# A change to a kernel

A Trainium2 kernel in raw Bass. Each change is traced through the code before it is run; then its result is given, and at the end why.

## The inputs

From the reference program:

~~~python
kernel_name = 'mk_macaron_d2_jaxref_r8_3030d6'
~~~

The reference program's inputs, by name, type and shape:

~~~text
L0_attn_x: float32 [4, 256, 256]
L0_attn_wq: float32 [256, 256]
L0_attn_wk: float32 [256, 256]
L0_attn_wv: float32 [256, 256]
L0_attn_tau: float32 [1]
L0_attn_nu: float32 [1]
L0_ffn_gate_w: float32 [16, 256]
L0_ffn_expert_gate_up: float32 [16, 352, 256]
L0_ffn_expert_down: float32 [16, 256, 176]
L0_ffn_shared_gate_up: float32 [1408, 256]
L0_ffn_shared_down: float32 [256, 704]
L0_ffn_shared_gate_vec: float32 [1, 256]
L1_attn_in_proj_w: float32 [512, 256]
L1_attn_gate_proj_w: float32 [512, 256]
L1_attn_out_proj_w: float32 [256, 512]
L1_attn_conv_w: float32 [512, 4]
L1_attn_conv_b: float32 [512]
L1_attn_dt_w: float32 [8, 64]
L1_attn_dt_b: float32 [8]
L1_attn_A_log: float32 [8, 64]
L1_attn_Bp: float32 [8, 64]
L1_attn_Cp: float32 [8, 64]
L1_attn_Dp: float32 [8, 64]
L1_ffn_gate_weight: float32 [32, 256]
L1_ffn_gate_up_proj: float32 [32, 192, 256]
L1_ffn_down_proj: float32 [32, 256, 96]
~~~

## The kernel

This version passes the check below. Parts that the changes do not touch are left out, as marked.

~~~python
from contextlib import ExitStack
import concourse.bass as bass
from concourse import mybir
F32 = mybir.dt.float32
F16 = mybir.dt.float16
I32 = mybir.dt.int32
ALU = mybir.AluOpType
ACT = mybir.ActivationFunctionType
AX = mybir.AxisListType
ds = bass.ds
P = 128
B, T, D = 4, 256, 256
TILES = B * T // P
KC = D // P
HALVES = 2
HT = TILES // HALVES
HN = HT * P
EPS = 1e-5
E0, K0, I0, SI0 = 16, 4, 176, 704
E1, K1, I1 = 32, 8, 96
KEEP = 0.8
EP = 32
PARTS = 3
NCH0 = -(-(E0 * I0 + SI0) // P)
NCH1 = E1 * I1 // P
CW = 2 * KC * P + D
HEADS, HD = 16, 16
INNER, TAPS, SHEADS = 512, 4, 8
CC = INNER // P
WCH0 = NCH0 + KC * 3 * D // CW
WCH1 = NCH1 + (KC * 2 * INNER + CC * D) // CW
SLOTS = 4
NV = TAPS + 5
W_SCALE = 256.0
C_SCALE = 4096.0
BIG = 3.0e38
FFN_STAGES = (0, 2, 3, 5)
ATTN_STAGE, SSM_STAGE = 1, 4
PASSES = len(FFN_STAGES) * HALVES
NCH = [NCH0] * 4 + [NCH1] * 4
BASE = [sum(NCH[:r]) for r in range(PASSES)]
LAG = 2
SEL_CUT = 12
PRE = -1
GAPS = {PRE: 9, 1: 7, 2: 7, 5: 8, 6: 8}
def make_plan():
    plan = {}
    lns = []
    def put(r, c, name, arg, pos="B"):
        plan.setdefault((r, c), []).append((name, arg, pos))
    def ln(s, h, r, c):
        n = len(lns)
        lns.append((s, h))
        put(r, c, "ln_stats", n)
        put(r, c, "ln_pow", n)
        put(r, c + 1, "ln_xn", n)
        put(r, c + 2, "ln_turn", n)
        put(r, c + 3, "ln_hi", n, "A")
        put(r, c + 3, "ln_lo", n)
        return c + 4
    def route(q, r, c):
        put(r, c, "logits", q)
        put(r, c, "route_top", q)
        put(r, c, "route_exp", q)
        if q >= 4:
            c += 1
            put(r, c, "route_keep", q)
        put(r, c + 1, "route_weights", q)
        put(r, c + 2, "route_parts", q)
        put(r, c + 3, "c_turn", q)
        put(r, c + 3, "c_copy", q)
    def attn(h, r):
        for t in range(4):
            n = 4 * h + t
            put(r, 6 + t, "qkv", n)
            put(r, 7 + t, "qkv_copy", n, "A")
            put(r, 7 + t, "qkv_square", n)
            put(r, 8 + t, "qkv_sum", n)
            if t % 2:
                put(r, 9 + t - (t == 3), "qkv_norm", n // 2)
            put(r, 10 + t, "qkv_scale", n)
            put(r, 11 + t, "qkv_hi", n)
            put(r, 11 + t, "k_lo", n)
            put(r, 11 + t, "q_lo", n)
            put(r, 12 + t, "qk_turn", n)
            put(r, 13 + t, "q_copy", n, "A")
            put(r, 13 + t, "k_copy", n)
        for i in range(8):
            n = 16 * h + 2 * i
            c = 17 + i
            put(r, c, "scores", n, "A")
            put(r, c, "p_exp", n, "A")
            put(r, c, "p_lo", n)
            put(r, c, "scores", n + 1)
            put(r, c, "p_exp", n + 1)
            put(r, c + 1, "p_lo", n + 1, "A")
            put(r, c + 1, "pv", n)
            put(r, c + 1, "pv", n + 1)
            put(r, c + 1, "o_copy", n // 2)
            if i % 4 == 3:
                put(r, c + 1, "o_add", 2 * h + i // 4)
        return 25
    def ssm(h, r):
        for cc in range(CC):
            n = CC * h + cc
            put(r, 6 + cc, "proj", n)
            put(r, 8 + cc, "x_tanh", n, "A")
            put(r, 8 + cc, "x_silu", n)
            put(r, 9 + cc, "z", n)
        for cc in range(CC):
            n = CC * h + cc
            put(r, 7 + cc, "x_pad", n, "A")
            put(r, 7 + cc, "g_tanh", n)
            put(r, 7 + cc, "x_conv", n)
        put(r, 13, "sp_arg", h)
        put(r, 13, "sp_exp", h)
        put(r, 14, "sp_one", h)
        put(r, 14, "sp_ln", h)
        put(r, 15, "sp_dt", h)
        put(r, 15, "x_skip", CC * h)
        for cc in range(CC):
            n = CC * h + cc
            put(r, 16 + cc, "dt_spread", n, "A")
            put(r, 16 + cc, "decay", n)
            put(r, 17 + cc, "y", n)
            put(r, 17 + cc, "y_hi", n)
            put(r, 17 + cc, "y_lo", n)
            if cc + 1 < CC:
                put(r, 17 + cc, "x_skip", n + 1)
            put(r, 18 + cc, "out_proj", n)
        for cc in range(CC):
            put(r, 16 + cc, "scan", CC * h + cc)
        put(r, 22, "ssm_add", h)
        return 22
    route(0, PRE, ln(0, 0, PRE, 0))
    route(1, 0, ln(0, 1, 0, 4))
    for h, r in ((0, 1), (1, 2)):
        put(r, 1, "ffn_add", r - 1)
        ln(1, h, r, 2 - (h == 0) * 0)
        c = attn(h, r)
        route(2 + h, r, ln(2, h, r, c))
    put(3, 1, "ffn_add", 2)
    route(4, 3, ln(3, 0, 3, 4))
    put(4, 1, "ffn_add", 3)
    route(5, 4, ln(3, 1, 4, 4))
    for h, r in ((0, 5), (1, 6)):
        put(r, 1, "ffn_add", r - 1)
        ln(4, h, r, 2)
        c = ssm(h, r)
        route(6 + h, r, ln(5, h, r, c))
    put(7, 1, "ffn_add", 6)
    return plan, lns
def build(nc, x_in, w0_in, w1_in, rw_in, sel0_in, sel1_in, const_in, tau_in, nu_in, vec_in,
          dtw_in, dtb_in, head_in, out):
    plan, lns = make_plan()
    ctx = ExitStack()
    with ctx:
        def sb(name, shape, dt=F32):
            return ctx.enter_context(nc.sbuf_tensor(name, shape, dt))
        def sem(name):
            return ctx.enter_context(nc.semaphore(name))
        x = sb("x", [P, TILES, D])
        whi = sb("whi", [P, WCH0 * CW], F16)
        wlo = sb("wlo", [P, WCH0 * CW], F16)
        stage = sb("stage", [P, SLOTS, CW])
        sel = sb("sel", [PARTS * EP, NCH0 * P], F16)
        xn = sb("xn", [P, HT, D])
        xhi = sb("xhi", [P, KC, HALVES * HN], F16)
        xlo = sb("xlo", [P, KC, HALVES * HN], F16)
        const = sb("const", [P, 2 * P])
        ident = const[:, 0:P]
        tri = const[:, P:2 * P]
# ... lines 173 to 181 left out
        rstd = sb("rstd", [P, HT])
        logits = sb("logits", [P, HT, EP])
        replaced = sb("replaced", [P, HT, EP])
        picked = sb("picked", [P, HT, EP])
# ... lines 186 to 205 left out
        SCR = 12384
        scr = sb("scr", [P, SCR])
        at = [0]
        def carve(n32):
            at[0] += n32
            assert at[0] <= SCR, at[0]
            return scr[:, at[0] - n32:at[0]]
        VW = 2 * (HD + 1)
        raw01 = carve(2 * 3 * D)
# ... lines 215 to 226 left out
        more = carve(2 * 768)
        raw = [(raw01 if t < 2 else more)[:, 3 * D * (t % 2):3 * D * (t % 2 + 1)] for t in range(4)]
        def part4(k, off):
            two = (parts if k < 2 else more)[:, off:off + 768].bitcast(F16)
            return two.rearrange("p (b h c) -> p b h c", b=2, h=2)[:, k % 2, :, :]
        phi = [part4(k, 0) for k in range(4)]
        plo = [part4(k, 768) for k in range(4)]
        onum = carve(2 * HEADS * (HD + 1)).rearrange("p (t h c) -> p t h c", t=2, c=HD + 1)
        ss = sb("ss", [P, 2, 48])
# ... lines 236 to 240 left out
        ntau = sb("ntau", [P, 1])
        at[0] = 0
        vec = sb("vec", [P, CC, NV])
        dtw = sb("dtw", [P, CC, SHEADS])
# ... lines 245 to 253 left out
        decay = carve(HN)
# ... lines 255 to 261 left out
        DT = 0
        ps = ctx.enter_context(nc.psum_tensor("ps", [P, 8, 512], F32))
        G_BANK, U_BANK, F_BANK, ACC = 0, 1, 2, 3
# ... lines 265 to 269 left out
        consts_loaded, small_loaded, sel_loaded = sem("consts_loaded"), sem("small_loaded"), sem("sel_loaded")
        stage_loaded = [sem(f"stage_loaded{k}") for k in range(SLOTS)]
        sel1_loaded = [sem(f"sel1_loaded{k}") for k in range(2)]
# ... lines 273 to 275 left out
        dve_step, pool_step = sem("dve_step"), sem("pool_step")
# ... lines 277 to 279 left out
        cparts_ready, c_turned, cT_ready = sem("cparts_ready"), sem("c_turned"), sem("cT_ready")
# ... lines 281 to 285 left out
        qkv_ready, raw_done, sq_done, ss_done = sem("qkv_ready"), sem("raw_done"), sem("sq_done"), sem("ss_done")
# ... lines 287 to 298 left out
        def added(s):
            return s + 1 + (s >= ATTN_STAGE)
        def stage_of(r):
            return FFN_STAGES[r // 2]
        def ln_of(s, h):
            return lns.index((s, h)) + 1
        def run(chunk, piece, down=None):
            waiting = []
            for r in range(PRE, PASSES):
                n = NCH[r] if r >= 0 else 0
                c = 0
                while c < n + GAPS.get(r, 0) or (r == PASSES - 1 and waiting):
                    quiet = 0
                    while c >= 4 and c % 4 == 0 and c + 4 * quiet + 4 <= n and \
                            not any((r, c + 4 * quiet + k) in plan for k in range(4)):
                        quiet += 1
                    if quiet > 1:
# ... lines 316 to 320 left out
                        c += 4 * quiet
                        waiting = [(r, c - 2), (r, c - 1)] if down else []
                        continue
                    def side(pos):
                        for name, arg, where in plan.get((r, c), ()):
                            if where == pos:
                                piece(name, arg)
# ... lines 328 to 330 left out
                    else:
                        side("A")
                    if down and (c >= n or len(waiting) > LAG) and waiting:
                        a, b = waiting.pop(0)
                        down(a, b, b % 4)
                    if not down and c >= n and waiting:
                        waiting.pop(0)
                    if not down and len(waiting) > LAG:
                        waiting.pop(0)
                    side("B")
# ... lines 341 to 343 left out
        def _(sp_):
# ... lines 345 to 347 left out
            def load(src, k):
                sp_.dma_start(stage[:, k, :], src).then_inc(stage_loaded[k], 16)
            sp_.dma_start(const[:, :], const_in).then_inc(consts_loaded, 16)
            sp_.dma_start(rw[:, :], rw_in).then_inc(consts_loaded, 16)
            for g in range(SLOTS):
                load(w0_in[g], g)
                if g == 0:
                    sp_.dma_start(sel[:, 0:NCH0 * P], sel0_in).then_inc(sel_loaded, 16)
                    sp_.dma_start(x[:, HT:TILES, :], xv[:, HT:TILES, :]).then_inc(x_loaded[1], 16)
            with sp_.Fori(1, NCH0 // SLOTS) as i:
# ... lines 358 to 368 left out
            with sp_.Fori(0, WCH1 // SLOTS) as i:
                for k in range(SLOTS):
                    sp_.wait_ge(w_split, i * SLOTS + (WCH0 + k - SLOTS + 1))
                    load(w1_in[ds(i * SLOTS + k, 1), :, :].rearrange("a p n -> (a p) n"), (WCH0 + k) % SLOTS)
            for k, (a, b) in enumerate(((0, SEL_CUT), (SEL_CUT, NCH1))):
                sp_.wait_ge(up_ready, BASE[3] + b)
                sp_.dma_start(sel[:, a * P:b * P], sel1_in[:, a * P:b * P]).then_inc(sel1_loaded[k], 16)
            sp_.wait_ge(x_added[1], added(ATTN_STAGE))
            sp_.dma_start(heads, head_in).then_inc(heads_loaded, 16)
# ... lines 378 to 383 left out
        SPLIT_AHEAD, SPLIT_BEHIND = 2, 3
        def splits(r, c, k):
            if r == PRE:
                return [(c, c, 0, c)] if c < SPLIT_AHEAD else []
            if r == 0:
                k = k + SPLIT_AHEAD
                return [(c + SPLIT_AHEAD, c + SPLIT_AHEAD, c + (k // 4 * 4 - k + SPLIT_AHEAD), k % 4)]
            if r == 3 and (not isinstance(c, int) or c >= SPLIT_BEHIND):
                k = k - SPLIT_BEHIND + WCH0
                return [(c - SPLIT_BEHIND, c + (WCH0 - SPLIT_BEHIND), c - SPLIT_BEHIND + WCH0 - k % 4, k % 4)]
            if r == 4 and isinstance(c, int) and c < SPLIT_BEHIND + WCH1 - NCH0:
                j = NCH0 - SPLIT_BEHIND + c
                return [(j, WCH0 + j, (WCH0 + j) // 4 * 4, (WCH0 + j) % 4)]
            return []
        @block.gpsimd
        def _(pool):
# ... lines 400 to 408 left out
            pool.wait_ge(pool_consts, 4)
            def split(j, g, k):
                pool.wait_ge(w_scaled, g * 2 + 2)
                pool.tensor_tensor(wlo[:, ds(j * CW, CW)], stage[:, k, :], whi[:, ds(j * CW, CW)],
                                   ALU.subtract).then_inc(w_split, 1)
            def chunk(r, c, k, side):
                side("A")
                pool.wait_ge(hi_done, c + (BASE[r] + 1))
                pool.tensor_tensor(hlo[:, k, :], hid[:, k % 2, :], hhi[:, k, :], ALU.subtract).then_inc(lo_done, 1)
                for j, g, _, slot in splits(r, c, k):
                    split(j, g, slot)
            def piece(name, n):
                if name == "ln_pow":
                    pool.wait_ge(ln_var, HT * (n + 1))
                    pool.tensor_scalar(rstd[:, :], meanvar[:, :, 1], EPS, 1.0, ALU.add, ALU.mult)\
                        .then_inc(pool_step, 1)
                    pool.wait_ge(pool_step, n + 1)
                    pool.tensor_tensor(rstd[:, :], rstd[:, :], minus_half[:, :], ALU.pow).then_inc(ln_rstd, 1)
                elif name == "qkv_square":
                    pool.wait_ge(raw_done, n + 1)
                    if n:
                        pool.wait_ge(ss_done, n)
                    pool.tensor_tensor(squares, raw[n % 4], raw[n % 4], ALU.mult).then_inc(sq_done, 1)
                elif name == "qkv_scale":
                    pool.wait_ge(rnorm_done, n // 2 + 1)
                    v = raw[n % 4].rearrange("p (h d) -> p h d", d=HD)
                    w = rnorm[:, n // 2 % 2, 48 * (n % 2):48 * (n % 2) + 48].unsqueeze(2).to_broadcast([P, 48, HD])
                    pool.tensor_tensor(v, v, w, ALU.mult).then_inc(scaled, 1)
                elif name == "q_lo":
                    pool.wait_ge(qkv_his, n + 1)
                    src = raw[n % 4][:, 0:D].rearrange("p (h d) -> p h d", d=HD)\
                        .unsqueeze(2).to_broadcast([P, HEADS, 2, HD])
                    pool.tensor_tensor(q4[:, n % 2, :, 2:4, :], src, q4[:, n % 2, :, 0:2, :], ALU.subtract)\
                        .then_inc(q_los, 1)
                elif name == "p_lo":
                    pool.wait_ge(p_his, n + 1)
                    pool.tensor_tensor(plo[n % 4], prob[:, n % 2, :, :], phi[n % 4], ALU.subtract).then_inc(p_los, 1)
                elif name == "x_skip":
                    pool.wait_ge(xs_done, n + 1)
                    pool.wait_ge(dt_done, n // CC + 1)
                    if n:
                        pool.wait_ge(y_done, n)
                    pool.wait_ge(dve_consts, 2)
                    pool.tensor_scalar(skip, xs[:, n % CC, :], vec[:, n % CC, 8:9], 1.0, ALU.mult, ALU.mult)\
                        .then_inc(skip_done, 1)
                elif name == "y_lo":
                    pool.wait_ge(chi_done, n + 1)
                    pool.tensor_tensor(clo[:, n % 2, :], comb, chi[:, n % 2, :], ALU.subtract).then_inc(clo_done, 1)
                elif name == "ln_stats" and n == 0:
                    for j in range(SPLIT_AHEAD):
                        split(j, j, j)
            chunk.eng = pool
            run(chunk, piece)
        @block.scalar
        def _(act):
            act.wait_ge(consts_loaded, 32)
            act.copy(ident16[:, :], ident).then_inc(act_consts, 1)
            def chunk(r, c, k, side):
                act.wait_ge(gate_ready, c + (BASE[r] + 1))
                if not (isinstance(c, int) and BASE[r] + c < 2):
                    act.wait_ge(act_done, c + (BASE[r] - 1))
                act.activation(gtanh[:, k % 2, :], ps[:, G_BANK, :], ACT.Tanh, scale=0.5 / W_SCALE)\
                    .then_inc(tanh_done, 1)
                side("A")
                act.wait_ge(h_ready, c + (BASE[r] + 1))
                if not (isinstance(c, int) and BASE[r] + c < 4):
                    act.wait_ge(down_done, c + (BASE[r] - 3))
                act.activation(hhi[:, k, :], hid[:, k % 2, :], ACT.Copy).then_inc(hi_done, 1)
            def piece(name, n):
                if name == "ln_hi":
                    h = lns[n][1]
                    act.wait_ge(ln_turned, HT * (n + 1))
                    act.activation(xhi[:, :, HN * h:HN * (h + 1)], ps[:, S0:S0 + 2, :], ACT.Copy).then_inc(x_hi, 1)
                elif name == "route_exp":
                    args = n if n < 4 else 2 * n - 4
                    act.wait_ge(exp_in, args + 1)
                    if n < 4:
                        act.activation(expd[:, :, 0:E0], below[:, :, 0:E0], ACT.Exp).then_inc(exp_out, 1)
                        act.activation(sgate[:, :, :], logits[:, :, E0:E0 + 1], ACT.Tanh, scale=0.5)\
                            .then_inc(exp_out, 1)
                    else:
                        act.activation(exp8[:, :, :], below8[:, :, :], ACT.Exp).then_inc(exp_out, 1)
                        act.wait_ge(exp_in, args + 2)
                        act.activation(expd[:, :, :], below[:, :, :], ACT.Exp).then_inc(exp_out, 1)
                elif name == "c_copy":
                    act.wait_ge(c_turned, n + 1)
                    act.activation(cT[:, n % 2, :], ps[0:PARTS * EP, S2, 0:HN // 2].bitcast(F16), ACT.Copy)\
                        .then_inc(cT_ready, 1)
                elif name == "qkv_copy":
                    act.wait_ge(qkv_ready, n + 1)
                    if n >= 4:
                        act.wait_ge(x_added[0], added(ATTN_STAGE))
                    act.activation(raw[n % 4], flat[:, S0 * 512:S0 * 512 + 3 * D], ACT.Copy).then_inc(raw_done, 1)
                elif name == "qkv_hi":
                    act.wait_ge(scaled, n + 1)
                    if n >= 2:
                        act.wait_ge(qk_turned, n - 1)
                    for m, dst in enumerate((q4[:, n % 2, :, 0:2, :], k4[:, n % 2, :, 0:3:2, :])):
                        src = raw[n % 4][:, m * D:(m + 1) * D].rearrange("p (h d) -> p h d", d=HD)\
                            .unsqueeze(2).to_broadcast([P, HEADS, 2, HD])
                        act.activation(dst, src, ACT.Copy)
                    act.activation(vaug[:, n % 4, :, 0:HD], raw[n % 4][:, 2 * D:3 * D].rearrange("p (h d) -> p h d", d=HD),
                                   ACT.Copy).then_inc(qkv_his, 1)
                elif name == "q_copy":
                    act.wait_ge(qk_turned, n + 1)
                    act.activation(q4T[:, n // 2 % 2, :, P * (n % 2):P * (n % 2) + P],
                                   ps[:, S0, :].bitcast(F16).rearrange("p (r n) -> p r n", n=P), ACT.Copy)\
                        .then_inc(q_copied, 1)
                elif name == "p_exp":
# ... lines 518 to 527 left out
                    act.activation(phi[n % 4], prob[:, n % 2, :, :], ACT.Copy).then_inc(p_his, 1)
                elif name == "x_pad":
                    act.wait_ge(proj_ready, n + 1)
                    if n >= 2:
# ... lines 532 to 537 left out
                    act.activation(conv[:, n % 2, :].rearrange("p (s n) -> p s n", s=2), xpad[:, n % 2, :, 0:T],
                                   ACT.Identity, bias=vec[:, n % CC, TAPS:TAPS + 1], scale=vec[:, n % CC, 0:1])\
                        .then_inc(tap0_done, 1)
                elif name == "g_tanh":
                    act.wait_ge(g_ready, n + 1)
                    act.activation(gt[:, n % CC, :], ps[:, S1, :], ACT.Tanh, scale=0.5 / W_SCALE).then_inc(gtanh_done, 1)
                elif name == "x_tanh":
                    act.wait_ge(conv_done, 3 * (n + 1))
                    if n:
                        act.wait_ge(xs_done, n)
                    act.activation(ctanh, conv[:, n % 2, :], ACT.Tanh, scale=0.5).then_inc(ctanh_done, 1)
                elif name == "sp_exp":
                    act.wait_ge(nabs_done, n + 1)
                    act.activation(sp[0:SHEADS, 3, :], sp[0:SHEADS, 2, :], ACT.Exp).then_inc(e_done, 1)
                elif name == "sp_ln":
                    act.wait_ge(one_done, n + 1)
                    act.activation(sp[0:SHEADS, 5, :], sp[0:SHEADS, 4, :], ACT.Ln).then_inc(ln_done, 1)
                elif name == "decay":
                    act.wait_ge(dt_ready, n + 1)
                    if n % CC:
                        act.wait_ge(scan_done, n)
                    act.activation(decay, ps[:, S2, :], ACT.Exp, scale=nega[:, n % CC:n % CC + 1]).then_inc(decay_done, 1)
                elif name == "y_hi":
                    act.wait_ge(comb_done, n + 1)
                    if n >= 2:
                        act.wait_ge(outp_done, n - 1)
                    act.activation(chi[:, n % 2, :], comb, ACT.Copy).then_inc(chi_done, 1)
                elif name == "sp_arg" and n == 0:
                    pass
                elif name == "ffn_add" and n == 0:
                    act.wait_ge(small_loaded, 16 * 5)
                    act.activation(nega[:, :], vec[:, :, TAPS + 1], ACT.Exp).then_inc(act_consts, 1)
            chunk.eng = act
            run(chunk, piece)
        @block.tensor
        def _(pe):
            pe.wait_ge(consts_loaded, 32)
            pe.wait_ge(act_consts, 1)
            pe.wait_ge(pool_consts, 4)
            pe.wait_ge(rw_split, 3)
            def chunk(r, c, k, side):
                t0 = HN * (r % 2)
                if isinstance(c, int) and c == 0:
                    pe.wait_ge(x_lo, ln_of(stage_of(r), r % 2))
                    pe.wait_ge(cT_ready, r + 1)
                    if r < 4:
                        pe.wait_ge(sel_loaded, 16)
                    else:
                        for part in sel1_loaded:
                            pe.wait_ge(part, 16)
                if r in (0, 4):
                    pe.wait_ge(w_split, c + ((WCH0 if r else 0) + 1))
                first = isinstance(c, int) and BASE[r] + c == 0
                for part, bank, free in ((0, G_BANK, act_done), (1, U_BANK, h_ready)):
                    if not first:
                        pe.wait_ge(free, c + BASE[r])
                    n = 0
                    for kc in range(KC):
                        off = c * CW + (part * KC + kc) * P
                        for w, a in ((whi, xhi), (whi, xlo), (wlo, xhi)):
                            mm = pe.matmul(ps[:, bank, :], w[:, ds(off, P)], a[:, kc, t0:t0 + HN],
                                           start=(n == 0), stop=(n == 3 * KC - 1))
                            n += 1
                    if part == 0:
                        mm.then_inc(gate_ready, 1)
                side("A")
                pe.matmul(ps[:, F_BANK, :], sel[:, ds(c * P, P)], cT[:, r % 2, :], start=True, stop=True)\
                    .then_inc(up_ready, 1)
            def down(r, c, k):
                if isinstance(c, int) and c == 0:
                    if r:
                        pe.wait_ge(x_added[(r - 1) % 2], added(stage_of(r - 1)))
                    for b in range(2):
                        pe.matmul(ps[:, ACC + b, :], zero16[:, :], xhi[:, 0, 0:HN] if r % 2 == 0 else xhi[:, 0, HN:2 * HN],
                                  start=True, stop=False, skip_group_check=True)
                pe.wait_ge(lo_done, c + (BASE[r] + 1))
                off = c * CW + 2 * KC * P
                last = isinstance(c, int) and c == NCH[r] - 1
                for i in range(HT):
                    for a, w in ((hhi, whi), (hhi, wlo), (hlo, whi)):
                        mm = pe.matmul(acc[:, i, :], a[:, k, i * P:(i + 1) * P], w[:, ds(off, D)],
                                       start=False, stop=last, skip_group_check=True)
                mm.then_inc(down_done, 1)
            def piece(name, n):
                if name == "ln_turn":
                    if n:
                        pe.wait_ge(x_lo, n)
                    for i in range(HT):
                        pe.wait_ge(ln_xn, HT * n + i + 1)
                        for kc in range(KC):
                            mm = pe.transpose(ps[:, S0 + kc, i * P:(i + 1) * P], xn[:, i, kc * P:(kc + 1) * P], ident)
                        mm.then_inc(ln_turned, 1)
                elif name == "logits":
                    h, kind = n % 2, n // 4
                    pe.wait_ge(x_lo, ln_of(stage_of(n), h))
                    if n:
                        pe.wait_ge(cT_ready, n)
                    for i in range(HT):
                        t = HN * h + i * P
# ... lines 637 to 644 left out
                    mm.then_inc(logits_ready, 1)
                elif name == "c_turn":
                    pe.wait_ge(cparts_ready, 3 * (n + 1))
                    for i in range(HT):
                        mm = pe.transpose(ps[0:PARTS * EP, S2, i * P // 2:(i + 1) * P // 2].bitcast(F16),
                                          cparts[:, i, :], ident16[:, :])
                    mm.then_inc(c_turned, 1)
                elif name == "qkv":
                    pe.wait_ge(x_lo, ln_of(ATTN_STAGE, n // 4))
                    pe.wait_ge(w_split, WCH0)
# ... lines 655 to 664 left out
                    mm.then_inc(qkv_ready, 1)
                elif name == "qk_turn":
                    pe.wait_ge(k_los, n + 1)
                    pe.wait_ge(q_los, n + 1)
# ... lines 669 to 677 left out
                elif name == "scores":
                    pe.wait_ge(q_copied, n // 16 * 4 + 4)
                    pe.wait_ge(k_copied, n // 16 * 4 + 4)
                    if n:
                        pe.wait_ge(p_exped, n)
                    else:
                        pe.wait_ge(dve_consts, 1)
                    b, p = n // 8 % 2, n % 8
# ... lines 686 to 696 left out
                elif name == "pv":
                    pe.wait_ge(p_los, n + 1)
                    if n % 2 == 0 and n:
                        pe.wait_ge(o_copied, n // 2)
                    b = n // 8 % 2
                    for j in range(2):
                        head = 2 * (n % 8) + j
                        for qb in range(2):
                            o = (qb * 4 + head % 4) * VW
                            terms = [(a, kb) for kb in range(qb + 1) for a in (phi, plo)]
                            for m, (a, kb) in enumerate(terms):
                                col = qb * P if kb == 0 else T
                                mm = pe.matmul(ps[:, S2, o:o + VW], a[n % 4][:, j, col:col + P],
                                               vaug[:, 2 * b + kb, head, :], start=(m == 0), stop=(m == len(terms) - 1))
                    mm.then_inc(pv_done, 1)
                elif name == "proj":
                    h, cc = n // CC, n % CC
                    if cc == 0:
                        pe.wait_ge(x_lo, ln_of(SSM_STAGE, h))
                        pe.wait_ge(w_split, WCH0 + WCH1)
                    else:
                        pe.wait_ge(xpad_done, n)
                        pe.wait_ge(gtanh_done, n)
                    for part, done in ((0, proj_ready), (1, g_ready)):
                        k = 0
                        for kc in range(KC):
                            off = NCH1 * CW + kc * 2 * INNER + part * INNER + cc * P
                            for w, a in ((whi, xhi), (whi, xlo), (wlo, xhi)):
                                mm = pe.matmul(ps[:, S0 + part, :], w[:, off:off + P], a[:, kc, HN * h:HN * (h + 1)],
                                               start=(k == 0), stop=(k == 3 * KC - 1))
                                k += 1
                        mm.then_inc(done, 1)
                elif name == "z":
# ... lines 730 to 733 left out
                    if cc == CC - 1:
                        mm.then_inc(z_ready, 1)
                elif name == "dt_spread":
                    cc = n % CC
                    pe.wait_ge(dt_done, n // CC + 1)
# ... lines 739 to 742 left out
                    pe.matmul(ps[:, S2, :], heads[:, cc, :], sp[0:SHEADS, DT, :], start=True, stop=True)\
                        .then_inc(dt_ready, 1)
                elif name == "out_proj":
                    cc = n % CC
                    if cc == 0:
# ... lines 748 to 760 left out
        def _(dve):
            count = [0]
            def step(ins):
                count[0] += 1
                ins.then_inc(dve_step, 1)
                dve.wait_ge(dve_step, count[0])
            def bc(a, n):
                return a.unsqueeze(2).to_broadcast([P, HT, n])
            def split(r, j, g, quarter, k):
                if r == 0 or r == PRE:
                    i = quarter if isinstance(quarter, int) else None
                dve.wait_ge(stage_loaded[k], quarter * 4 + 16)
                if r in (3, 4):
                    dve.wait_ge(down_done, j + (BASE[3] + 1))
                dve.tensor_scalar(whi[:, ds(j * CW, CW)], stage[:, k, :], W_SCALE, None, ALU.mult).then_inc(w_scaled, 1)
                dve.tensor_scalar(stage[:, k, :], stage[:, k, :], W_SCALE, None, ALU.mult).then_inc(w_scaled, 1)
            def chunk(r, c, k, side):
# ... lines 778 to 780 left out
                dve.wait_ge(tanh_done, c + (base + 1))
                if not (isinstance(c, int) and base + c < 2):
                    dve.wait_ge(lo_done, c + (base - 1))
                dve.scalar_tensor_tensor(out=a, in0=gtanh[:, k % 2, :], scalar=1.0, in1=ps[:, G_BANK, :],
                                         op0=ALU.add, op1=ALU.mult).then_inc(act_done, 1)
                dve.wait_ge(act_done, c + (base + 1))
                dve.wait_ge(up_ready, c + (base + 1))
                dve.tensor_tensor(a, a, ps[:, F_BANK, :], ALU.mult).then_inc(fac_done, 1)
                dve.wait_ge(fac_done, c + (base + 1))
                dve.scalar_tensor_tensor(out=a, in0=a, scalar=0.5 / (W_SCALE * W_SCALE * C_SCALE), in1=ps[:, U_BANK, :],
                                         op0=ALU.mult, op1=ALU.mult).then_inc(h_ready, 1)
                for j, g, quarter, slot in splits(r, c, k):
                    split(r, j, g, quarter, slot)
            def add_to_x(bank, h, scale):
                for b in range(2):
                    xb = x[:, HT * h + 2 * b:HT * h + 2 * b + 2, :].rearrange("p t c -> p (t c)")
                    ins = dve.scalar_tensor_tensor(out=xb, in0=ps[:, bank + b, :], scalar=scale, in1=xb,
                                                   op0=ALU.mult, op1=ALU.add)
                ins.then_inc(x_added[h], 1)
            def ffn_add(r):
                dve.wait_ge(down_done, BASE[r] + NCH[r])
                add_to_x(ACC, r % 2, 0.5 / W_SCALE)
            def piece(name, n):
                if name == "ln_stats":
                    s, h = lns[n]
                    if n == 0:
                        for j in range(SPLIT_AHEAD):
                            split(PRE, j, j, 0, j)
                    if s == 0:
                        dve.wait_ge(x_loaded[h], 16)
                    else:
                        dve.wait_ge(x_added[h], added(s - 1))
                    for i in range(HT):
                        ins = dve.bn_stats(stats[:, i, :], x[:, HT * h + i, :])
                    step(ins)
                    for i in range(HT):
                        dve.bn_aggr(meanvar[:, i, :], stats[:, i, :]).then_inc(ln_var, 1)
                elif name == "ln_xn":
                    s, h = lns[n]
                    dve.wait_ge(ln_var, HT * (n + 1))
                    dve.wait_ge(ln_rstd, n + 1)
                    if n:
                        dve.wait_ge(ln_turned, HT * n)
                    for i in range(HT):
                        dve.tensor_scalar(xn[:, i, :], x[:, HT * h + i, :], meanvar[:, i, 0:1], rstd[:, i:i + 1],
                                          ALU.subtract, ALU.mult).then_inc(ln_xn, 1)
                elif name == "ln_lo":
                    h = lns[n][1]
                    dve.wait_ge(x_hi, n + 1)
                    half = slice(HN * h, HN * (h + 1))
                    dve.tensor_tensor(xlo[:, :, half], ps[:, S0:S0 + 2, :], xhi[:, :, half], ALU.subtract)\
                        .then_inc(x_lo, 1)
                elif name == "route_top":
                    e = E0 if n < 4 else E1
                    dve.wait_ge(pool_consts, 4)
                    dve.wait_ge(logits_ready, n + 1)
                    step(dve.tensor_scalar(logits[:, :, :], ps[:, S2, 0:HT * EP].rearrange("p (t e) -> p t e", e=EP),
                                           1.0 / W_SCALE, None, ALU.mult))
                    for i in range(HT):
                        ins = dve.max(top8[:, i, :], logits[:, i, 0:e])
                    step(ins)
                    if n >= 4:
                        dve.tensor_tensor(below8[:, :, :], top8[:, :, :], top8[:, :, 0:1].to_broadcast([P, HT, 8]),
                                          ALU.subtract).then_inc(exp_in, 1)
                    dve.tensor_tensor(below[:, :, 0:e], logits[:, :, 0:e], top8[:, :, 0:1].to_broadcast([P, HT, e]),
                                      ALU.subtract).then_inc(exp_in, 1)
                    if n < 4:
                        dve.tensor_copy(to_replace[:, :, 0:K0], top8[:, :, 0:K0])
                        step(dve.memset(to_replace[:, :, K0:8], BIG))
                elif name == "route_keep":
                    dve.wait_ge(exp_out, 2 * n + 1)
                    step(dve.tensor_reduce(esum[:, :], exp8[:, :, :], AX.X, ALU.add))
                    step(dve.reciprocal(erec[:, :], esum[:, :]))
                    step(dve.tensor_tensor(exp8[:, :, :], exp8[:, :, :], bc(erec[:, :], 8), ALU.mult))
                    dve.memset(active[:, :, 0:1], 1.0)
                    for i in range(HT):
                        ins = dve.tensor_tensor_scan(cum8[:, i, :], ones8[:, :], exp8[:, i, :], 0.0, ALU.mult, ALU.add)
# ... lines 858 to 862 left out
                elif name == "route_weights":
                    e = E0 if n < 4 else E1
                    for i in range(HT):
                        ins = dve.match_replace(replaced[:, i, 0:e], to_replace[:, i, :], logits[:, i, 0:e], -BIG)
                    step(ins)
                    step(dve.tensor_tensor(picked[:, :, 0:e], replaced[:, :, 0:e], logits[:, :, 0:e], ALU.not_equal))
                    dve.wait_ge(exp_out, 2 * n + 2)
                    step(dve.tensor_tensor(picked[:, :, 0:e], picked[:, :, 0:e], expd[:, :, 0:e], ALU.mult))
# ... lines 871 to 877 left out
                elif name == "route_parts":
                    if n:
                        dve.wait_ge(c_turned, n)
                    for k in range(PARTS):
                        part = cparts[:, :, k * EP:(k + 1) * EP]
                        dve.tensor_copy(part, combine[:, :, :]).then_inc(cparts_ready, 1)
                        dve.wait_ge(cparts_ready, 3 * n + k + 1)
                        if k < PARTS - 1:
                            step(dve.tensor_tensor(combine[:, :, :], combine[:, :, :], part, ALU.subtract))
                elif name == "ffn_add":
                    ffn_add(n)
# ... lines 889 to 895 left out
                    if n == 4:
# ... lines 897 to 901 left out
                        dve.tensor_scalar(vec[:, :, TAPS + 2], vec[:, :, TAPS + 2], 0.5, None, ALU.mult)\
                            .then_inc(dve_consts, 1)
                elif name == "qkv_sum":
                    dve.wait_ge(sq_done, n + 1)
                    dve.tensor_reduce(ss[:, n % 2, :], squares.rearrange("p (h d) -> p h d", d=HD), AX.X, ALU.add)\
                        .then_inc(ss_done, 1)
                elif name == "qkv_norm":
                    dve.wait_ge(ss_done, 2 * n + 2)
                    s = ss[:, :, :].rearrange("p t h -> p (t h)")
# ... lines 911 to 923 left out
                    dve.tensor_scalar(q, q, tau[:, 0:1], None, ALU.mult).then_inc(rnorm_done, 1)
                elif name == "k_lo":
                    dve.wait_ge(qkv_his, n + 1)
                    src = raw[n % 4][:, D:2 * D].rearrange("p (h d) -> p h d", d=HD)\
                        .unsqueeze(2).to_broadcast([P, HEADS, 2, HD])
                    dve.tensor_tensor(k4[:, n % 2, :, 1:4:2, :], src, k4[:, n % 2, :, 0:3:2, :], ALU.subtract)
                    dve.tensor_tensor(vaug[:, n % 4, :, HD + 1:2 * HD + 1],
                                      raw[n % 4][:, 2 * D:3 * D].rearrange("p (h d) -> p h d", d=HD),
                                      vaug[:, n % 4, :, 0:HD], ALU.subtract).then_inc(k_los, 1)
                elif name == "k_copy":
                    dve.wait_ge(qk_turned, n + 1)
                    dve.tensor_copy(k4T[:, n // 2 % 2, :, P * (n % 2):P * (n % 2) + P],
# ... lines 936 to 1017 left out
def lay_out(i):
# ... lines 1019 to 1021 left out
    def chunks(gate, up, down, n):
        res = np.zeros((n, P, CW), f)
        for part, w in ((0, gate), (1, up)):
            res[:, :, part * D:(part + 1) * D] = \
                w.reshape(KC, P, n, P).transpose(2, 1, 0, 3).reshape(n, P, KC * P)
        res[:, :, 2 * D:] = down.reshape(n, P, D)
        return res
    def per_partition(w):
        return w.reshape(KC, P, -1).transpose(1, 0, 2).reshape(P, -1, CW).transpose(1, 0, 2)
# ... lines 1031 to 1059 left out
    for n, e in ((0, expert0), (1, expert1)):
        out[f"sel{n}_in"] = np.tile(e[None, :] == np.arange(EP)[:, None], (PARTS, 1)).astype(np.float16)
# ... lines 1062 to 1073 left out
_ORDER = ["x_in", "w0_in", "w1_in", "rw_in", "sel0_in", "sel1_in", "const_in", "tau_in", "nu_in", "vec_in",
          "dtw_in", "dtb_in", "head_in"]
def kernel(**inputs):
# ... lines 1077 to 1082 left out
    args = [nc.dram_tensor(n, arrays[n].shape, _mybir.dt.from_np(arrays[n].dtype), kind="ExternalInput").ap()
            for n in _ORDER]
    args.append(nc.dram_tensor("out", (B * T, D), _mybir.dt.float32, kind="ExternalOutput").ap())
# ... lines 1086 to 1089 left out
~~~

## The check

Each version is built for the chip and then run in the instruction-level simulator with its race detector on. The run must end, and the outputs must be finite and agree with the reference within bounds. A version can fail by a data race, a semaphore race, a deadlock, NaN or inf, wrong values, a read of memory that it has not written, or a refusal by the build. The simulator fills memory that was never written with NaN and refuses most reads of bytes that still belong to an earlier tile.

## Change 1, to the kernel above

~~~diff
--- before.py
+++ after.py
@@ -42,11 +42,14 @@
 LAG = 2
 SEL_CUT = 12
 PRE = -1
-GAPS = {PRE: 9, 1: 7, 2: 7, 5: 8, 6: 8}
+GAPS = {PRE: 6}
 def make_plan():
     plan = {}
     lns = []
     def put(r, c, name, arg, pos="B"):
+        n = NCH[r] if r >= 0 else GAPS[r]
+        if c >= n:
+            r, c = r + 1, c - n
         plan.setdefault((r, c), []).append((name, arg, pos))
     def ln(s, h, r, c):
         n = len(lns)
@@ -54,12 +57,14 @@
         put(r, c, "ln_stats", n)
         put(r, c, "ln_pow", n)
         put(r, c + 1, "ln_xn", n)
-        put(r, c + 2, "ln_turn", n)
-        put(r, c + 3, "ln_hi", n, "A")
-        put(r, c + 3, "ln_lo", n)
-        return c + 4
+        if n == 0:
+            put(r, c + 1, "first_weights", 0)
+        put(r, c + 2, "ln_turn", n, "A")
+        put(r, c + 2, "ln_hi", n, "A")
+        put(r, c + 2, "ln_lo", n)
+        return c + 3
     def route(q, r, c):
-        put(r, c, "logits", q)
+        put(r, c, "logits", q, "A")
         put(r, c, "route_top", q)
         put(r, c, "route_exp", q)
         if q >= 4:
@@ -67,27 +72,28 @@
             put(r, c, "route_keep", q)
         put(r, c + 1, "route_weights", q)
         put(r, c + 2, "route_parts", q)
-        put(r, c + 3, "c_turn", q)
-        put(r, c + 3, "c_copy", q)
+        put(r, c + 3, "c_turn", q, "A")
+        put(r, c + 3, "c_copy", q, "A")
     def attn(h, r):
-        for t in range(4):
-            n = 4 * h + t
-            put(r, 6 + t, "qkv", n)
-            put(r, 7 + t, "qkv_copy", n, "A")
-            put(r, 7 + t, "qkv_square", n)
-            put(r, 8 + t, "qkv_sum", n)
-            if t % 2:
-                put(r, 9 + t - (t == 3), "qkv_norm", n // 2)
-            put(r, 10 + t, "qkv_scale", n)
-            put(r, 11 + t, "qkv_hi", n)
-            put(r, 11 + t, "k_lo", n)
-            put(r, 11 + t, "q_lo", n)
-            put(r, 12 + t, "qk_turn", n)
-            put(r, 13 + t, "q_copy", n, "A")
-            put(r, 13 + t, "k_copy", n)
+        def at(name, *slots):
+            for t, (c, pos) in enumerate(slots):
+                put(r, c, name, 4 * h + t, pos)
+        at("qkv", (4, "B"), (5, "A"), (5, "B"), (6, "A"))
+        at("qkv_copy", (4, "B"), (5, "A"), (5, "B"), (6, "A"))
+        at("qkv_square", (5, "A"), (5, "B"), (6, "A"), (6, "B"))
+        at("qkv_sum", (5, "B"), (6, "B"), (6, "B"), (7, "B"))
+        put(r, 6, "qkv_norm", 2 * h)
+        put(r, 7, "qkv_norm", 2 * h + 1)
+        at("qkv_scale", (7, "A"), (7, "B"), (8, "A"), (8, "B"))
+        at("qkv_hi", (7, "B"), (8, "A"), (8, "B"), (9, "A"))
+        at("k_lo", (8, "B"), (8, "B"), (9, "B"), (10, "A"))
+        at("q_lo", (9, "A"), (9, "A"), (9, "B"), (10, "A"))
+        at("qk_turn", (9, "B"), (10, "A"), (10, "B"), (11, "A"))
+        at("q_copy", (9, "B"), (10, "A"), (10, "B"), (11, "A"))
+        at("k_copy", (9, "B"), (10, "B"), (10, "B"), (11, "B"))
         for i in range(8):
             n = 16 * h + 2 * i
-            c = 17 + i
+            c = 12 + i
             put(r, c, "scores", n, "A")
             put(r, c, "p_exp", n, "A")
             put(r, c, "p_lo", n)
@@ -99,44 +105,42 @@
             put(r, c + 1, "o_copy", n // 2)
             if i % 4 == 3:
                 put(r, c + 1, "o_add", 2 * h + i // 4)
-        return 25
+        return 20
     def ssm(h, r):
         for cc in range(CC):
             n = CC * h + cc
-            put(r, 6 + cc, "proj", n)
-            put(r, 8 + cc, "x_tanh", n, "A")
-            put(r, 8 + cc, "x_silu", n)
-            put(r, 9 + cc, "z", n)
+            put(r, 4 + cc, "proj", n)
+            put(r, 5 + cc, "x_pad", n, "A")
+            put(r, 5 + cc, "g_tanh", n, "A")
+            put(r, 6 + cc, "x_tanh", n, "A")
+            put(r, 6 + cc, "x_silu", n)
+            put(r, 6 + cc, "z", n)
+        for cc in range(CC):
+            put(r, 5 + cc, "x_conv", CC * h + cc)
+        put(r, 10, "sp_arg", h, "A")
+        put(r, 10, "sp_exp", h, "A")
+        put(r, 10, "sp_one", h)
+        put(r, 11, "sp_ln", h, "A")
+        put(r, 11, "sp_dt", h)
+        put(r, 11, "x_skip", CC * h)
         for cc in range(CC):
             n = CC * h + cc
-            put(r, 7 + cc, "x_pad", n, "A")
-            put(r, 7 + cc, "g_tanh", n)
-            put(r, 7 + cc, "x_conv", n)
-        put(r, 13, "sp_arg", h)
-        put(r, 13, "sp_exp", h)
-        put(r, 14, "sp_one", h)
-        put(r, 14, "sp_ln", h)
-        put(r, 15, "sp_dt", h)
-        put(r, 15, "x_skip", CC * h)
-        for cc in range(CC):
-            n = CC * h + cc
-            put(r, 16 + cc, "dt_spread", n, "A")
-            put(r, 16 + cc, "decay", n)
-            put(r, 17 + cc, "y", n)
-            put(r, 17 + cc, "y_hi", n)
-            put(r, 17 + cc, "y_lo", n)
+            put(r, 12 + cc, "dt_spread", n, "A")
+            put(r, 12 + cc, "decay", n, "A")
+            put(r, 12 + cc, "scan", n)
+            put(r, 12 + cc, "y", n)
             if cc + 1 < CC:
-                put(r, 17 + cc, "x_skip", n + 1)
-            put(r, 18 + cc, "out_proj", n)
-        for cc in range(CC):
-            put(r, 16 + cc, "scan", CC * h + cc)
-        put(r, 22, "ssm_add", h)
-        return 22
+                put(r, 12 + cc, "x_skip", n + 1)
+            put(r, 13 + cc, "y_hi", n, "A")
+            put(r, 13 + cc, "y_lo", n, "A")
+            put(r, 13 + cc, "out_proj", n)
+        put(r, 17, "ssm_add", h, "A")
+        return 17
     route(0, PRE, ln(0, 0, PRE, 0))
     route(1, 0, ln(0, 1, 0, 4))
     for h, r in ((0, 1), (1, 2)):
         put(r, 1, "ffn_add", r - 1)
-        ln(1, h, r, 2 - (h == 0) * 0)
+        ln(1, h, r, 1)
         c = attn(h, r)
         route(2 + h, r, ln(2, h, r, c))
     put(3, 1, "ffn_add", 2)
@@ -145,7 +149,7 @@
     route(5, 4, ln(3, 1, 4, 4))
     for h, r in ((0, 5), (1, 6)):
         put(r, 1, "ffn_add", r - 1)
-        ln(4, h, r, 2)
+        ln(4, h, r, 1)
         c = ssm(h, r)
         route(6 + h, r, ln(5, h, r, c))
     put(7, 1, "ffn_add", 6)
@@ -454,7 +458,7 @@
                 elif name == "y_lo":
                     pool.wait_ge(chi_done, n + 1)
                     pool.tensor_tensor(clo[:, n % 2, :], comb, chi[:, n % 2, :], ALU.subtract).then_inc(clo_done, 1)
-                elif name == "ln_stats" and n == 0:
+                elif name == "first_weights":
                     for j in range(SPLIT_AHEAD):
                         split(j, j, j)
             chunk.eng = pool
@@ -579,12 +583,6 @@
                 t0 = HN * (r % 2)
                 if isinstance(c, int) and c == 0:
                     pe.wait_ge(x_lo, ln_of(stage_of(r), r % 2))
-                    pe.wait_ge(cT_ready, r + 1)
-                    if r < 4:
-                        pe.wait_ge(sel_loaded, 16)
-                    else:
-                        for part in sel1_loaded:
-                            pe.wait_ge(part, 16)
                 if r in (0, 4):
                     pe.wait_ge(w_split, c + ((WCH0 if r else 0) + 1))
                 first = isinstance(c, int) and BASE[r] + c == 0
@@ -601,6 +599,10 @@
                     if part == 0:
                         mm.then_inc(gate_ready, 1)
                 side("A")
+                if isinstance(c, int) and c == 0:
+                    pe.wait_ge(cT_ready, r + 1)
+                    for part in (sel1_loaded if r >= 4 else [sel_loaded]):
+                        pe.wait_ge(part, 16)
                 pe.matmul(ps[:, F_BANK, :], sel[:, ds(c * P, P)], cT[:, r % 2, :], start=True, stop=True)\
                     .then_inc(up_ready, 1)
             def down(r, c, k):
@@ -803,9 +805,6 @@
             def piece(name, n):
                 if name == "ln_stats":
                     s, h = lns[n]
-                    if n == 0:
-                        for j in range(SPLIT_AHEAD):
-                            split(PRE, j, j, 0, j)
                     if s == 0:
                         dve.wait_ge(x_loaded[h], 16)
                     else:
@@ -830,6 +829,9 @@
                     half = slice(HN * h, HN * (h + 1))
                     dve.tensor_tensor(xlo[:, :, half], ps[:, S0:S0 + 2, :], xhi[:, :, half], ALU.subtract)\
                         .then_inc(x_lo, 1)
+                elif name == "first_weights":
+                    for j in range(SPLIT_AHEAD):
+                        split(PRE, j, j, 0, j)
                 elif name == "route_top":
                     e = E0 if n < 4 else E1
                     dve.wait_ge(pool_consts, 4)
~~~

### Trace

1. Hunks, in the diff's order.
 - GAPS: gap slots go, except 6 in PRE. `put` carries slots past a pass's end into the next pass.
 - `ln` takes 3 slots, with `ln_turn` and `ln_hi` at side A, and adds `first_weights`. It touches banks S0 and S0+1, xhi and xlo.
 - `route`: `logits`, `c_turn` and `c_copy` move to side A (bank S2, cT).
 - `attn`: new slots for all qkv pieces (raw, squares, ss, rnorm, q4, k4, S0 banks). Scores start at 12 and it returns 20.
 - `ssm`: new slots (xpad, conv, sp, decay, skip, comb, chi, clo). It returns 17.
 - Callers: `ln(1,...)` and `ln(4,...)` start at slot 1.
 - Pool and DVE: the first two weight splits move to `first_weights`.
 - PE: the waits on cT_ready and the sel semaphores move from before the gate matmuls to after side("A").

2. Sizes. NCH0 = ceil(3520/128) = 28 and NCH1 = 24. CW = 768, WCH0 = 30, WCH1 = 28. Both chunk counts are multiples of 4, so ring index k stays aligned across passes.

3. PRE. `ln(0,0,PRE,0)` gives stats 0, xn 1, first_weights 1, turn/hi/lo 2. `route(0,PRE,3)` gives logits 3, weights 4, parts 5, and c_turn at 6, which `put` turns into (0,0) side A. Does chunk 0 wait for a cT made later? PE issues the gate and up matmuls, then side A `c_turn`, whose `cparts_ready` 3 comes from DVE slot PRE 5. ACT runs tanh, then `c_copy` at side A, giving `cT_ready` 1. Only then does PE meet `pe.wait_ge(cT_ready, r + 1)`. No cycle.

4. The moved waits. The only chunk matmul reading sel and cT is the F_BANK one, and it is still behind `cT_ready` and `sel_loaded`. The gate matmuls read whi, wlo, xhi and xlo, covered by `w_split` and `x_lo`. Closed.

5. First weights. DVE splits slots 0 and 1 at PRE 1, and Pool waits `w_scaled` 2 and 4 in its own PRE 1. PE asks `w_split` 1 at (0,0). DVE's `ln_xn(0)` comes before the split and needs Pool's `ln_pow(0)`, which sits in PRE 0. No cycle.

6. Lost gaps. After r=0, waiting holds chunks 26 and 27. PE runs down(0,26) at (1,0) and down(0,27) at (1,1). DVE `ffn_add(0)` at (1,1) B waits `down_done` 28, and PE's down(1,0) at (1,2) waits `x_added[0]` 1. The same count holds at (2,1) and (3,1). For down(3,0), added(2) = 4, reached by `ffn_add(2)` at (3,1). Closed.

7. xhi halves. In r=1 the chunks read half 1 while ln(1,0) writes half 0 at (1,3). The r=0 gate matmuls precede that ln_turn on PE, and the Trainium skill's TensorE page says matmuls complete in program order, so `ln_turned` covers them. xlo follows through `x_hi`. Closed.

8. qkv in r=1, h=0. PE: qkv 0 at 4B, 1 at 5A, 2 at 5B, 3 at 6A. ACT copies sit in the same slots. Pool squares: 0 at 5A, 1 at 5B, 2 at 6A, 3 at 6B. Does Pool's square(2), waiting `ss_done` 2 at 6A, hold up the DVE that must give it? DVE chunk 6 waits `lo_done` base+5, met by Pool's chunk 4. DVE then reaches sum(1) at 6B. No cycle. Square(3) waits `ss_done` 3, from sum(2), also at 6B; that sum needs only square(2).

9. DVE order in slot 6. `at("qkv_sum", (5, "B"), (6, "B"), (6, "B"), (7, "B"))` appends sum(1) and sum(2) to plan[(1,6)]. Only afterwards does `put(r, 6, "qkv_norm", 2 * h)` append norm(0). `side` runs the list in insertion order, so DVE issues sum(0), sum(1), sum(2), norm(0).
 In the old plan the loop put sum(1) at 9 and norm(0) at 10 during t=1. Sum(2) was put at 10 during t=2, behind norm(0).

10. Does ss have room for three tiles? `ss = sb("ss", [P, 2, 48])` and `dve.tensor_reduce(ss[:, n % 2, :], ...)`: sum(0) writes row 0, sum(1) row 1, sum(2) row 0 again. Norm(0) then takes `s = ss[:, :, :].rearrange(...)`, both rows. Row 0 now holds tile 2's sums, while `qkv_scale` of tile 0 uses the norms built from row 0. Tile 0 of half 0 would be scaled by tile 2's norms.

11. Is the write by sum(2) ordered before norm(0)'s read? Norm(0) waits `dve.wait_ge(ss_done, 2 * n + 2)`, that is 2, met by sum(1). Sum(2) gives the third increment. After it, no printed wait on DVE precedes the use of `s`. The lines of norm after `s` are left out, so the exact first reader is unseen. The Trainium skill's VectorE page says DRAIN does not make a same-engine read-after-write safe without a semaphore, and a consumer may read stale bytes. The kernel's own `step` helper waits after such writes. Row 0 is therefore written by sum(2) and read by norm(0) with only a wait for the earlier sum. This holds for every schedule.

12. Second pair. Sum(3) is at 7B before norm(1) at 7B, which waits `ss_done` 4. Rows 0 and 1 hold tiles 2 and 3, so this pair is right. For h=1 in r=2 the slots repeat: norm(2) waits `ss_done` 6 while sum(6) is the seventh. The same fault occurs again.

13. S0 reuse by qk_turn(0) at 9B after qkv(3) at 6A. Pool's q_lo(0) at 9A comes after square(3), which waited `raw_done` 4, so the bank has been read out. Scores wait 4 on both copied semaphores. Closed.

14. ssm. proj(1) at 5B waits `xpad_done` 1 and `gtanh_done` 1, both given on ACT at 5A. `route(6,5,20)` puts logits at 20, keep at 21, weights at 22, parts at 23 and c_turn at 24, carried to (6,0) side A, the same shape as step 3. Conv, scan and y bodies are partly left out; the printed lines show no fault, and they come after the attention passes anyway.

15. Weighing. Routing, weight splits and lost gaps close. The fault is the third sum placed ahead of norm(0) on a two-row ss. It gives wrong norms, but before any output is compared, the read of row 0 follows an unwaited write by the previous DVE instruction, which the race detector should meet first in pass 1. Wrong values would remain if same-engine order were accepted. The forecast is a data race on ss.

Verdict before the run: it fails with a data race (chance of passing: 4 in 100).

### Result

The version failed with a data race.

~~~text
RaceCondition: Single-core race (core 0)
READ(ss) without proper synchronization with prior op WRITE(ss) which is DVE instruction #261, but this READ is only synchronized with DVE instructions through #260.
Prior Instruction I-10201 : DVE TensorReduce wait:S[sq_done]>=3 out=[dt.float32@ss_set:[[96, 128], [1, 48]]] in=[dt.float32@scr_set+8768:[[12384, 128], [16, 48], [1, 16]]] op=AluOpType.add axis=AxisListType.X  update:S[ss_done]++1
Current Instruction I-10203 : DVE TensorScalarPtr wait:S[ss_done]>=2 out=[dt.int32@newton_set+96:[[288, 128], [1, 96]]] in=[dt.int32@ss_set:[[96, 128], [1, 96]], 1] op0=AluOpType.logical_shift_right reverse0=False op1=AluOpType.bypass reverse1=False apply_transpose=False is_tensor_scalar_addr=False is_scalar_tensor_tensor=False is_tensor_tensor_scan=False negate_second_output=False  update:S[dve_step]++1
~~~

## Trying a fix

Steps 9 to 11: the message's #261, `sq_done` 3, is sum(2); the `ss_done` 2 reader is norm(0). Norm(0) must precede sum(2), slots kept. Likewise ACT places `qkv_hi`(3), waiting `qk_turned` 2, before `q_copy`(0), which turn(1) likely awaits to reuse S0; slot 10 reorders them.

~~~diff
--- before.py
+++ after.py
@@ -82,9 +82,11 @@
         at("qkv_copy", (4, "B"), (5, "A"), (5, "B"), (6, "A"))
         at("qkv_square", (5, "A"), (5, "B"), (6, "A"), (6, "B"))
-        at("qkv_sum", (5, "B"), (6, "B"), (6, "B"), (7, "B"))
+        at("qkv_sum", (5, "B"), (6, "B"))
         put(r, 6, "qkv_norm", 2 * h)
+        put(r, 6, "qkv_sum", 4 * h + 2)
+        put(r, 7, "qkv_sum", 4 * h + 3)
         put(r, 7, "qkv_norm", 2 * h + 1)
         at("qkv_scale", (7, "A"), (7, "B"), (8, "A"), (8, "B"))
-        at("qkv_hi", (7, "B"), (8, "A"), (8, "B"), (9, "A"))
+        at("qkv_hi", (7, "B"), (8, "A"), (8, "B"), (10, "A"))
         at("k_lo", (8, "B"), (8, "B"), (9, "B"), (10, "A"))
         at("q_lo", (9, "A"), (9, "A"), (9, "B"), (10, "A"))
~~~

Norm(0) now reads tiles 0 and 1 before sum(2) reuses row 0, and square(3) still gets `ss_done` 3 in slot 6. `qkv_hi`(3) at 10A follows `q_copy`(0) and is inserted before `q_copy`(1); both can run after turn(1). DVE's `k_lo`(3) and Pool's `q_lo`(3), at 10A, need nothing later. The remaining risk is the moved ssm pieces, whose bodies are partly left out. Passing is more likely than not. Chance of passing: 68 in 100.

The patched version passed the check.

The run confirms that the patched order passes the check; it was not run on a chip. For `ss` the patch cures the fault: row 0 is reused only after norm(0) has read it. The move of `qkv_hi`(3) guessed at the left-out lines of `qk_turn`, and no run tested it alone, so its need is not proven. "slots kept" holds for the sums; `qkv_hi`(3) goes from 9A to 10A, one slot of the change's tighter plan.

## Why change 1 failed

The rule that decides the case: a rotating row may be written again only after the reader of its old contents, and a count that an earlier write already meets does not cover a later one. It comes from `ss[:, n % 2, :]`, which has two rows, while norm(0) reads both.

In the kernel before the change, the loop over `t` inserted norm(0) at t=1 and sum(2) at t=2, so the order held although both stood in slot 10.

The code shows that row 0 no longer belongs to tile 0 even if the write lands in order. The Trainium skill's VectorE page adds that a same-engine read after write without a semaphore can be stale. A chip could find tile 2's sums in row 0, which are wrong for tile 0, or by luck still tile 0's; that is not run.

The trace in hindsight. The forecast was right, by the real cause. Steps 9 to 11 decided it, and they hold.

The "Closed" of step 13 is too wide: of the turns, it checks S0 only for qk_turn(0). On ACT, qkv_hi(3) at 9A waits `qk_turned` 2, which qk_turn(1) gives, while q_copy(0), which reads all of bank S0, comes later at 9B. By what q_copy(1) reads, qk_turn(1) likely writes that bank again. It then either waits for q_copy(0), which is a deadlock, or may overwrite the bank before it is read. The lines of `qk_turn` that would decide are left out, and the failing run stopped before this point. The patched version has qkv_hi(3) at 10A, behind q_copy(0), so its pass does not settle which it was.

Step 11 left the first reader open because part of norm's body is left out; the message names it as a shift over all 96 columns of `ss`. Step 14 rested on left-out ssm lines; the patched version keeps those slots, and its pass shows that the check finds nothing there. The fault that step 12 named for h=1 is absent from the patched version too, since the new `put` lines place both halves alike.

To carry over. When pieces are moved between slots of a generated plan, write out the order within each slot on each engine, and compare each reader's wait count with the number of writes to its rotating buffer that can come before it.
